# A change to a kernel

A Trainium2 kernel in raw Bass. Each change is traced through the code before it is run; then its result is given, and at the end why.

## The inputs

From the reference program:

~~~python
kernel_name = 'mk_conv_preact_d2_conv_nchw256_r2_909901'
_drawn_inputs = setup_inputs
def setup_inputs(seed: int=0):
    np.random.seed(seed)
    _w = jnp.asarray
    def _rec_inputs():
        import jax
        import jax.numpy as jnp
        _gk = jax.random.key(seed)
        x = -0.000125 + 0.9999 * jax.random.normal(jax.random.fold_in(_gk, 1), (2, 128, 128, 128), jnp.float32)
        return x
    x = _rec_inputs()
    def _L0_conv_setup():
        import jax, jax.numpy as jnp
        import numpy as np
        DIM = 128
        NUM_HEADS = 16
        WS = 8
        key = jax.random.key(seed)
        ks = jax.random.split(key, 6)
        B, C, H, W = (2, DIM, 128, 128)
        std = 1.0 / np.sqrt(C)
        x = jax.random.normal(ks[0], (B, C, H, W), dtype=jnp.float32)
        ac_w = jax.random.normal(ks[1], (C,), dtype=jnp.float32) * std
        ac_b = jax.random.normal(ks[2], (C,), dtype=jnp.float32) * 0.01
        qkv_w = jax.random.normal(ks[3], (3 * C, C), dtype=jnp.float32) * std
        proj_w = jax.random.normal(ks[4], (C, C), dtype=jnp.float32) * std
        proj_b = jax.random.normal(ks[5], (C,), dtype=jnp.float32) * 0.01
        return {'x': x, 'ac_w': ac_w, 'ac_b': ac_b, 'qkv_w': qkv_w, 'proj_w': proj_w, 'proj_b': proj_b}
    _L0_conv_all = _L0_conv_setup()
    _L0_conv_in = {k: v for k, v in _L0_conv_all.items() if k in ('ac_w', 'ac_b', 'qkv_w', 'proj_w', 'proj_b')}
    del _L0_conv_all
    def _L1_conv_setup():
        import jax, jax.numpy as jnp
        import numpy as np
        key = jax.random.key(seed)
        k1, k2, k3 = jax.random.split(key, 3)
        B, C, H, Wd = (16, 128, 56, 56)
        inp = jax.random.normal(k1, (B, C, H, Wd), dtype=jnp.float32)
        W = jax.random.normal(k2, (C, C, 3, 3), dtype=jnp.float32) / np.sqrt(C * 9)
        bias = jax.random.uniform(k3, (C, 1, 1), dtype=jnp.float32)
        return {'inp': inp, 'W': W, 'bias': bias}
    _L1_conv_all = _L1_conv_setup()
    _L1_conv_in = {k: v for k, v in _L1_conv_all.items() if k in ('W', 'bias')}
    del _L1_conv_all
    return {'x': x, 'L0_conv_ac_w': _L0_conv_in['ac_w'], 'L0_conv_ac_b': _L0_conv_in['ac_b'], 'L0_conv_qkv_w': _L0_conv_in['qkv_w'], 'L0_conv_proj_w': _L0_conv_in['proj_w'], 'L0_conv_proj_b': _L0_conv_in['proj_b'], 'L1_conv_W': _L1_conv_in['W'], 'L1_conv_bias': _L1_conv_in['bias']}
def setup_inputs(seed=0):
    import zlib
    import numpy as np
    out = dict(_drawn_inputs(seed))
    spreads = {}
    factors = {'L0_conv_ac_b': 40.345, 'L0_conv_proj_b': 5.661}
    for name, (base, spread) in spreads.items():
        noise = np.random.default_rng([zlib.crc32(name.encode()), seed]).standard_normal(out[name].shape)
        drawn = base * np.exp(spread * noise) if base else spread * noise
        out[name] = jnp.asarray(drawn.astype(out[name].dtype))
    for name, factor in factors.items():
        out[name] = (out[name] * factor).astype(out[name].dtype)
    return out
~~~

## The kernel

This version passes the check below. Parts that the changes do not touch are left out, as marked.

~~~python
from contextlib import ExitStack
import concourse.bass as bass
from concourse import mybir
F32 = mybir.dt.float32
F16 = mybir.dt.float16
ALU = mybir.AluOpType
ACT = mybir.ActivationFunctionType
AX = mybir.AxisListType
P = 128
BATCH = 2
C = 128
SIDE = 128
PIX = SIDE * SIDE
HEADS, HD, WS = 16, 8, 8
WIN = WS * WS
GROUPS, GC = 32, 4
EPS = 1e-5
UW = 8
UT = UW * WIN
UCOL = UW * WS
ACROSS = SIDE // UCOL
UNITS = PIX // UT
HG, HJ = 4, 4
PAIRS = UW // 2
PARTS = 3
ROWS = HJ * HD * PARTS
MROWS = 2 * HJ
HP = HEADS // 2
VC = 4 * HD
BUFS = 3
G_MAX = 6.0
PAIR_MAX = 4096.0
# ... lines 33 to 35 left out
CROWS = 8
CUNITS = SIDE // CROWS
HALO = CROWS + 2
WIDE = SIDE + 2
TAPS = 9
CHUNK = 4
AHEAD = 4
# ... lines 43 to 48 stand in the diff
            return ctx.enter_context(nc.sbuf_tensor(name, shape, dt))
        img = sb("img", [P, SIDE, SIDE])
        q_stack = sb("q_stack", [P, BUFS, HG, UT], F16)
        k_stack = sb("k_stack", [P, BUFS, HG, HJ, UT], F16)
        v_ext = sb("v_ext", [P, BUFS, UW, HP, VC])
# ... lines 54 to 60 left out
        ident = sb("ident", [P, P])
        share = sb("share", [P, P])
        ones = sb("ones", [2, P])
        vecs = sb("vecs", [P, 4])
        st = sb("st", [P, UNITS, 6])
        sc = sb("sc", [P, 24])
        cf = sb("cf", [P, 12])
# ... lines 68 to 76 stand in the diff
        probs = part(1024, 2 * 512).rearrange("p (s t) -> p s t", s=2)
# ... lines 78 to 88 stand in the diff
        c_out = [part(4096 + i * 1024, 1024).rearrange("p (r c) -> p r c", r=CROWS) for i in range(2)]
        raw_qkv = part(0, 384).rearrange("p (t c) -> p t c", t=3)
        raw_proj = part(384, 256).rearrange("p (a c r) -> p a c r", a=2, c=4)
        raw_conv = part(640, C * TAPS).rearrange("p (i k) -> p i k", k=TAPS)
        ps = ctx.enter_context(nc.psum_tensor("ps", [P, 8, 512], F32))
        S_B, ST_B, PV_B, GA, GB = 0, 2, 4, 6, 7
        m4 = sb("m4", [P, HJ])
        names = {}
        def sem(name, per=1):
            s = ctx.enter_context(nc.semaphore(name))
            names[name] = (s, per)
            return s
        aff_done = sem("aff_done"); gpre_done = sem("gpre_done"); g32_done = sem("g32_done")
        g_hi_done = sem("g_hi_done", 2); g_lo_done = sem("g_lo_done", 2)
        q_done = sem("q_done"); k_done = sem("k_done"); v_done = sem("v_done", 2)
# ... lines 104 to 150 stand in the diff
            with eng.Fori(0, (CUNITS - 4) // 2) as t:
                one(t * 2 + 1, 1, False, False)
                one(t * 2 + 2, 0, False, False)
            for t in range(CUNITS - 3, CUNITS):
                one(t, t % 2, False, t == CUNITS - 1)
        def key_major(row, by_window=False):
            if by_window:
                return row.rearrange("p (w k) -> p k w", w=UW)
            return row.rearrange("p (k w) -> p k w", w=UW)
        def peeled(i, k):
            return isinstance(i, int) and i == k
        def before_last(t):
            return 1 if peeled(t, CUNITS - 2) else 0
        def v_heads(bank, parity):
# ... lines 165 to 171 stand in the diff
            sp.dma_start(raw_qkv, qkv_w.rearrange("(t d) c -> d t c", t=3)).then_inc(w_in, 16)
            for a in range(2):
                sp.dma_start(raw_proj[:, a, :, 0:2 * HD], proj_w[:, a * 64:(a + 1) * 64].rearrange("o (c r) -> o c r", r=16)).then_inc(w_in, 16)
            sp.dma_start(raw_conv, conv_w.rearrange("o i h w -> o i (h w)")).then_inc(w_in, 16)
            for i, v in enumerate((ac_w, ac_b, proj_b)):
                sp.dma_start(vecs[:, i:i + 1], v.rearrange("(c a) -> c a", a=1)).then_inc(w_in, 16)
# ... lines 178 to 183 stand in the diff
                    if "B" in on:
                        d, mb = n + 2, (m + 2) % BUFS
                        after(sp, stack_in, d - 1)
                        for s in (q_lo_done, q_hi_done, k_hi_done, k_lo_done):
                            after(sp, s, d)
                        both = stackd[mb].rearrange("a r s t -> r a s t")
                        sp.dma_start(both[:, :, 0:2, :], qk[:, :, :].rearrange("p (a s) t -> p a s t", s=2)).then_inc(qk_sent, 16)
                        sp.dma_start(both[:, :, 2, :], qk[:, 1:3, :]).then_inc(qk_sent, 16)
                        after(sp, qk_sent, d)
# ... lines 193 to 198 stand in the diff
                            sp.dma_start(k_stack[n_r * j:n_r * j + n_r, mb, :, j, :], k_rows[j]).then_inc(stack_in, 16)
                    if "C" in on:
                        d, mb = n + 1, (m + 1) % BUFS
                        after(sp, m_in, d - 1)
                        after(sp, m_hi_done, d)
                        after(sp, m_lo_done, d)
                        sp.dma_start(maxd[mb], m_pair[:, :, :]).then_inc(m_sent, 16)
                        after(sp, m_sent, d)
                        after(sp, st_done, d - BUFS)
                        sp.dma_start(q_stack[ROWS:ROWS + MROWS, mb, :, :].rearrange("r g (p t) -> r (g p) t", p=PAIRS),
                                     maxd[mb].rearrange("(a j) s t -> (j s) a t", j=HJ)).then_inc(m_in, 16)
                iterations(sp, b, one)
                def conv_one(t, par, top, bottom):
                    n = t + b * CUNITS
                    row = t * CROWS
# ... lines 214 to 229 left out
        def _(pool):
# ... lines 231 to 243 left out
            g.affine_select(out=ident[:, :], in_=ident[:, :], compare_op=ALU.not_equal, fill=1.0,
                            base=0, pattern=[[-1, P]], channel_multiplier=1).then_inc(pool_set, 1)
            pool.wait_ge(pool_set, 7)
            sv = share[:, :].rearrange("p (a c) -> p a c", c=GC)
            g.affine_select(out=sv, in_=sv, compare_op=ALU.is_ge, fill=0.0,
                            base=0, pattern=[[-GC, GROUPS], [0, GC]], channel_multiplier=1).then_inc(pool_set, 1)
            pool.wait_ge(pool_set, 8)
            mv = m4[ROWS:P, :]
            g.affine_select(out=mv, in_=mv, compare_op=ALU.is_ge, fill=0.0,
                            base=0, pattern=[[-2, HJ]], channel_multiplier=1).then_inc(pool_set, 1)
            pool.wait_ge(pool_set, 9)
            g.affine_select(out=sv, in_=sv, compare_op=ALU.is_ge, fill=0.0,
                            base=GC - 1, pattern=[[GC, GROUPS], [0, GC]], channel_multiplier=-1).then_inc(pool_set, 1)
            pool.wait_ge(pool_set, 10)
            g.affine_select(out=mv, in_=mv, compare_op=ALU.is_ge, fill=0.0,
                            base=1, pattern=[[2, HJ]], channel_multiplier=-1).then_inc(pool_set, 1)
            pool.wait_ge(pool_set, 11)
            g.memset(k_stack[:, :, :, :, :].bitcast(F32), 0.0).then_inc(pool_set, 1)
# ... lines 262 to 287 stand in the diff
                    after(pool, cev_done, n)
                    g.tensor_tensor(c_out[par][:, :, :], c_out[par][:, :, :],
                                    img[:, bass.ds(t * CROWS, CROWS), :], ALU.add).then_inc(cadd_done, 1)
                conv_units(pool, b, conv_one)
        @block.scalar
        def _(act):
            a = nc.scalar
            for n in COUNTED:
                s, per = names[n]
                act.sem_inc(s, AHEAD * per)
# ... lines 298 to 300 left out
            act.wait_ge(pe_step, 3)
            a.copy(w_hi[:, :, :], ps[:, 0, 0:3 * P].rearrange("p (t d) -> p t d", t=3)).then_inc(act_step, 1)
            act.wait_ge(pe_step, 4)
            a.copy(pw[:, :, :], ps[:, 1, 0:2 * P].rearrange("p (t d) -> p t d", t=2)).then_inc(act_step, 1)
            for j in range(3):
                k0, k1 = 4 * j, min(4 * j + 4, TAPS)
                act.wait_ge(pe_step, 5 + j)
# ... lines 308 to 313 stand in the diff
                        after(act, st_done, n, w + 1)
# ... lines 315 to 347 stand in the diff
                            act.wait_ge(coef_ready, 2 * b + 1)
# ... lines 349 to 369 stand in the diff
                    n = t + b * CUNITS
                    def high(t, n, par, r0, r1):
                        after(act, conv_done, n - 2)
                        a.activation(cx_hi[par][:, r0:r1, 1:1 + SIDE], img[:, bass.ds(t * CROWS - 1 + r0, r1 - r0), :],
                                     ACT.Identity, scale=cf[:, C_SLOPE:C_SLOPE + 1], bias=cf[:, C_OFF:C_OFF + 1]).then_inc(chi_done, 1)
                    if top:
                        act.wait_ge(coef_ready, 2 * b + 2)
# ... lines 377 to 379 left out
                    for c in range(2):
                        after(act, conv_done, n, c + 1)
                        after(act, out_done, n - 2)
                        a.activation(c_out[par][:, CHUNK * c:CHUNK * c + CHUNK, :],
                                     ps[:, 2 * par + c, :].rearrange("p (r c) -> p r c", r=CHUNK), ACT.Identity,
                                     scale=ws[:, R_CONV:R_CONV + 1], bias=vecs[:, 3:4]).then_inc(cev_done, 1)
                conv_units(act, b, conv_one)
        @block.vector
        def _(dve):
            v = nc.vector
            chain = [0]
            def link(ins):
                chain[0] += 1
                ins.then_inc(dve_step, 1)
                dve.wait_ge(dve_step, chain[0])
            dve.wait_ge(w_in, 16 * 8)
            v.tensor_reduce(am[:, 0:1], raw_qkv, AX.XY, ALU.max, apply_absolute_value=True).then_inc(amax_done, 1)
            v.tensor_reduce(am[:, 1:2], raw_conv, AX.XY, ALU.max, apply_absolute_value=True).then_inc(amax_done, 1)
            dve.wait_ge(pe_step, 1)
            link(v.tensor_reduce(am[0:2, 2:3], ps[0:2, 0, 0:P], AX.X, ALU.max))
            dve.wait_ge(pool_set, 7)
            v.tensor_scalar(am[0:2, 4:6], ident[0:2, 0:2], am[0:2, 2:3], None, ALU.mult).then_inc(diag_done, 1)
            dve.wait_ge(pe_step, 2)
            link(v.tensor_scalar(am[:, 6:8], ps[:, 0, 0:2], TINY, None, ALU.max))
            link(v.reciprocal(ws[:, 6:8], am[:, 6:8]))
            for col, src, f in ((S_QKV, ws[:, 6:7], QKV_SCALE), (S_CONV, ws[:, 7:8], CONV_SCALE),
                                (R_QKV, am[:, 6:7], 1.0 / QKV_SCALE), (R_CONV, am[:, 7:8], 1.0 / CONV_SCALE)):
# ... lines 407 to 412 stand in the diff
            for i in range(UNITS):
                dve.wait_ge(x_in[i // 8], 16)
                last = v.bn_stats(st[:, i, :], flat[:, i * UT:(i + 1) * UT])
            link(last)
            def norm(k):
# ... lines 418 to 420 left out
                v.bn_aggr(sc[:, 0:2], st[:, :, :].rearrange("p u s -> p (u s)")).then_inc(aggr_done, 1)
# ... lines 422 to 425 left out
                v.tensor_tensor(dev, t1, var, ALU.add).then_inc(dev_done, 1)
                dve.wait_ge(gvar_done, k + 1)
                v.tensor_scalar(gv, ps[:, GA, 1:2], EPS, None, ALU.add).then_inc(var_done, 1)
# ... lines 429 to 436 left out
            for c in range(3):
                if c == 0:
                    dve.wait_ge(act_step, 1)
                    link(v.tensor_tensor(w_lo[:, :, :], ps[:, 0, 0:3 * P].rearrange("p (t d) -> p t d", t=3), w_hi[:, :, :], ALU.subtract))
                k0, k1 = 4 * c, min(4 * c + 4, TAPS)
# ... lines 442 to 448 stand in the diff
            for b in range(BATCH):
                gm, r, t0, t1 = norm(2 * b)
                link(v.tensor_tensor(t0, r, vecs[:, 0:1], ALU.mult))
                link(v.tensor_tensor(t1, t0, gm, ALU.mult))
                link(v.tensor_tensor(sc[:, 9:10], vecs[:, 1:2], t1, ALU.subtract))
                link(v.tensor_tensor(cf[:, A_SLOPE:A_SLOPE + 1], t0, r, ALU.mult))
                link(v.tensor_tensor(cf[:, A_OFF:A_OFF + 1], sc[:, 9:10], r, ALU.mult))
                v.tensor_copy(cf[:, A_MEAN:A_MEAN + 1], gm).then_inc(coef_ready, 1)
# ... lines 457 to 474 stand in the diff
                            if p == 0 and h == 0:
                                after(dve, mt_done, n)
                            v.tensor_reduce(m_all[:, 0, 2 * h:2 * h + 2, p, :],
                                            ps[:, S_B + h, :].rearrange("p (g j k) -> p g j k", g=2, k=WIN), AX.X,
                                            ALU.max).then_inc(max_done, 1)
# ... lines 480 to 500 stand in the diff
                        after(dve, g32_done, n + 2)
                        v.scalar_tensor_tensor(out=gpre.rearrange("p (r c) -> p r c", r=WS),
                                               in0=img[:, bass.ds(row, WS), bass.ds(col, UCOL)],
# ... lines 504 to 524 stand in the diff
                gm, r, t0, t1 = norm(2 * b + 1)
                link(v.tensor_copy(cf[:, C_SLOPE:C_SLOPE + 1], r))
                link(v.tensor_tensor(t0, gm, r, ALU.mult))
                v.tensor_scalar(cf[:, C_OFF:C_OFF + 1], t0, -1.0, None, ALU.mult).then_inc(coef_ready, 1)
                dve.wait_ge(coef_ready, 2 * b + 2)
                for buf in cx_hi + cx_lo:
                    v.memset(buf[:, :, 0:WIDE:WIDE - 1], 0.0).then_inc(pads_zero, 1)
                for buf in (cx_hi[0], cx_lo[0]):
                    v.memset(buf[:, 0, 1:1 + SIDE], 0.0).then_inc(pads_zero, 1)
                def conv_one(t, par, top, bottom):
                    n = t + b * CUNITS
                    def low(t, n, par, r0, r1):
                        rows = cx32[:, r0:r1, :]
                        after(dve, clo_done, n - 1)
                        v.tensor_scalar(rows, img[:, bass.ds(t * CROWS - 1 + r0, r1 - r0), :],
                                        cf[:, C_SLOPE:C_SLOPE + 1], cf[:, C_OFF:C_OFF + 1], ALU.mult, ALU.add).then_inc(cx_done, 1)
# ... lines 541 to 566 left out
        def _(pe):
            t_ = nc.tensor
# ... lines 569 to 594 left out
            for b in range(BATCH):
                norm(2 * b)
                def one(i, m, on):
                    n = i + b * UNITS
                    def project(which, bank, event):
                        mb = (m + 2) % BUFS
                        three(ps[:, bank, :], w_hi[:, which, :], w_lo[:, which, :],
                              g_hi[:, mb, :, 0, :], g_lo[:, mb, :, 0, :]).then_inc(event, 1)
                    def v_rows(h):
                        mb = (m + 2) % BUFS
                        bank = GA + h
                        if h == 0:
                            after(pe, q_lo_done, n + 2)
                        else:
                            after(pe, k_lo_done, n + 2)
                        for w in range(4 * h, 4 * h + 4):
                            twice = [g[:, mb, w, :, :].rearrange("p e q -> p (e q)") for g in (g_hi, g_lo)]
# ... lines 612 to 619 stand in the diff
                            after(pe, max_done, n + 1, 2 * p + h - 1)
                            for gg in range(2):
                                for w in range(2):
# ... lines 623 to 630 stand in the diff
                        after(pe, exp_done, n, w - 1)
# ... lines 632 to 639 stand in the diff
                        if w % 4 == 0:
                            after(pe, o_done, n - 1, w // 4 + 1)
                        for hp in range(HP):
                            a, c = hp // 4, hp % 4
                            col = (w % 4) * P + a * WIN
                            mm = t_.matmul(ps[32 * c:32 * c + 32, PV_B + w // 4, col:col + WIN],
                                           v_ext[:, m, w, hp, :], probs[:, w % 2, hp * WIN:(hp + 1) * WIN],
                                           start=True, stop=True)
                        mm.then_inc(pv_done, 1)
                    def output(d):
                        after(pe, o_done, d)
                        for a in range(2):
                            mm = t_.matmul(ps[:, GB, :], pw[:, a, :], o_n[:, :, a, :], start=(a == 0), stop=(a == 1))
                        mm.then_inc(proj_done, 1)
                    if "B" in on:
                        after(pe, g_hi_done, n + 2)
                        after(pe, g_lo_done, n + 2)
                        after(pe, m_lo_done, n)
# ... lines 658 to 690 stand in the diff
                    n = t + b * CUNITS
                    after(pe, chi_done, n)
                    after(pe, clo_done, n)
                    if top:
                        pe.wait_ge(pads_zero, 8 * b + 6)
                    if bottom:
                        pe.wait_ge(pads_zero, 8 * b + 8)
                    for c in range(2):
                        after(pe, cev_done, n - 2, c + 1)
                        for k in range(TAPS):
                            rows = slice(CHUNK * c + k // 3, CHUNK * c + k // 3 + CHUNK)
                            cols = slice(k % 3, k % 3 + SIDE)
                            mm = three(ps[:, 2 * par + c, :], c_hi[:, k, :], c_lo[:, k, :],
                                       cx_hi[par][:, rows, cols], cx_lo[par][:, rows, cols],
                                       first=(k == 0), last=(k == TAPS - 1))
# ... lines 706 to 726 left out
~~~

## The check

Each version is built for the chip and then run in the instruction-level simulator with its race detector on. The run must end, and the outputs must be finite and agree with the reference within bounds. A version can fail by a data race, a semaphore race, a deadlock, NaN or inf, wrong values, a read of memory that it has not written, or a refusal by the build. The simulator fills memory that was never written with NaN and refuses most reads of bytes that still belong to an earlier tile.

## Change 1, to the kernel above

~~~diff
--- before.py
+++ after.py
@@ -43,6 +43,7 @@
 def build(nc, x, ac_w, ac_b, qkv_w, proj_w, proj_b, conv_w, conv_b, out):
     stackd = nc.dram_tensor("stack_scratch", [BUFS, 2, P, PARTS, UT], F16, kind="Internal").ap()
     maxd = nc.dram_tensor("max_scratch", [BUFS, PAIRS * HEADS, 2, P], F16, kind="Internal").ap()
+    zerod = nc.dram_tensor("zero_scratch", [MROWS, HG, UT], F16, kind="Internal").ap()
     ctx = ExitStack()
     with ctx:
         def sb(name, shape, dt=F32):
@@ -68,9 +69,8 @@
         am = sb("am", [P, 8])
         ws = sb("ws", [P, 8])
         m_all = sb("m_all", [P, 2, HG, PAIRS, HJ])
-        tick = sb("tick", [P, 1])
         m_pair = sb("m_pair", [PAIRS * HEADS, 2, P], F16)
-        work = sb("work", [P, 6912])
+        work = sb("work", [P, 6656])
         def part(at, n):
             return work[:, at:at + n]
         qk = part(0, 1024).bitcast(F16).rearrange("p (s t) -> p s t", s=4)
@@ -78,11 +78,11 @@
         aff = part(2048, 512)
         gpre = part(2560, 512)
         g32 = part(3072, 512)
-        rden = part(3584, 512)
-        rsh = part(4096, 512)
+        sums = part(3584, 512)
+        guess = part(4096, 512)
+        recip = part(6144, 512)
         o_n = part(4608, 1024).rearrange("p (w a q) -> p w a q", w=UW, a=2)
         res = part(5632, 512)
-        n16 = HALO * WIDE
         cx_hi = [part(i * 652, 650).bitcast(F16).rearrange("p (r c) -> p r c", r=HALO) for i in range(2)]
         cx_lo = [part(1304 + i * 652, 650).bitcast(F16).rearrange("p (r c) -> p r c", r=HALO) for i in range(2)]
         cx32 = part(2608, HALO * SIDE).rearrange("p (r c) -> p r c", r=HALO)
@@ -104,47 +104,50 @@
         q_hi_done = sem("q_hi_done"); q_lo_done = sem("q_lo_done")
         k_hi_done = sem("k_hi_done"); k_lo_done = sem("k_lo_done")
         v_even_done = sem("v_even_done", 2); v_odd_done = sem("v_odd_done", 2)
-        qk_sent = sem("qk_sent", 32); stack_in = sem("stack_in", 80)
+        qk_sent = sem("qk_sent", 32); stack_in = sem("stack_in", 96)
         s_done = sem("s_done", 8); max_done = sem("max_done", 8)
         mt_done = sem("mt_done"); m_hi_done = sem("m_hi_done"); m_lo_done = sem("m_lo_done")
         m_sent = sem("m_sent", 16); m_in = sem("m_in", 16)
         st_done = sem("st_done", 8); exp_done = sem("exp_done", 8); pv_done = sem("pv_done", 8)
-        rden_done = sem("rden_done", 2); rsh_done = sem("rsh_done", 2); o_done = sem("o_done", 2)
+        sums_done = sem("sums_done", 2); ln_done = sem("ln_done", 2); guess_done = sem("guess_done", 2)
+        near_done = sem("near_done", 2); recip_done = sem("recip_done", 2); o_done = sem("o_done", 2)
         proj_done = sem("proj_done"); res_done = sem("res_done"); x1_done = sem("x1_done")
         bn_done = sem("bn_done")
         chi_done = sem("chi_done"); cx_done = sem("cx_done"); clo_done = sem("clo_done")
         conv_done = sem("conv_done", 2); cev_done = sem("cev_done", 2); cadd_done = sem("cadd_done")
         out_done = sem("out_done", 16); next_in = sem("next_in", 16); nbn_done = sem("nbn_done")
         settled = sem("settled")
-        w_in = sem("w_in"); x_in = [sem(f"x_in{i}") for i in range(4)]
+        zeros_out = sem("zeros_out"); w_in = sem("w_in"); x_in = [sem(f"x_in{i}") for i in range(4)]
         pool_set = sem("pool_set"); pe_step = sem("pe_step"); act_step = sem("act_step")
         dve_step = sem("dve_step"); coef_ready = sem("coef_ready"); pads_zero = sem("pads_zero")
         aggr_done = sem("aggr_done"); gmean_done = sem("gmean_done"); dev_done = sem("dev_done")
         gvar_done = sem("gvar_done"); var_done = sem("var_done"); root_done = sem("root_done")
         amax_done = sem("amax_done"); diag_done = sem("diag_done"); scaled_done = sem("scaled_done")
         COUNTED = [n for n in names if n not in (
-            "settled w_in x_in0 x_in1 x_in2 x_in3 pool_set pe_step act_step dve_step coef_ready pads_zero "
+            "settled zeros_out w_in x_in0 x_in1 x_in2 x_in3 pool_set pe_step act_step dve_step coef_ready pads_zero "
             "amax_done diag_done scaled_done aggr_done gmean_done dev_done gvar_done var_done root_done".split())]
         def after(eng, s, unit, k=None):
             name = next(n for n, (h, _) in names.items() if h is s)
             per = names[name][1]
             eng.wait_ge(s, unit * per + (AHEAD * per + (per if k is None else k)))
             if eng is nc.sync:
-                eng.sem_inc(settled, 1)
+                settle(eng)
+        def settle(eng):
+            eng.sem_inc(settled, 1)
         def pixels(u):
             return (u // ACROSS) * WS, (u % ACROSS) * UCOL
         block = ctx.enter_context(nc.Block())
         def iterations(eng, b, one):
             def active(i):
-                return {s for s, lead in (("G", 3), ("B", 2), ("C", 1), ("D", 0), ("R", -1))
+                return {s for s, lead in (("G", 3), ("B", 2), ("C", 1), ("D", 0), ("R", -1), ("X", -2))
                         if 0 <= i + lead < UNITS}
-            first, turns = 1, (UNITS - 4) // BUFS
+            first, turns = 2, (UNITS - 5) // BUFS
             for i in range(-3, first):
                 one(i, i % BUFS, active(i))
             with eng.Fori(0, turns) as t:
                 for k in range(BUFS):
                     one(t * BUFS + (first + k), (first + k) % BUFS, active(first))
-            for i in range(first + turns * BUFS, UNITS + 1):
+            for i in range(first + turns * BUFS, UNITS + 2):
                 one(i, i % BUFS, active(i))
         def conv_units(eng, b, one):
             one(0, 0, True, False)
@@ -165,7 +168,7 @@
             rows = slice(64 * parity, 64 * parity + 64)
             return ps[rows, bank, :].rearrange("p (w h e d) -> p w h e d", w=4, e=2, d=HD)[:, :, :, parity, :]
         A_SLOPE, A_OFF, A_MEAN, C_SLOPE, C_OFF = 0, 1, 2, 3, 4
-        S_QKV, S_CONV, R_QKV, R_CONV, R_EXP = 0, 1, 2, 3, 4
+        S_QKV, S_CONV, R_QKV, R_CONV, R_EXP, R_RES = 0, 1, 2, 3, 4, 5
         @block.sync
         def _(sp):
             sp.wait_ge(pool_set, 1)
@@ -178,6 +181,9 @@
             sp.dma_start(vecs[:, 3:4], conv_b.rearrange("c a b -> c (a b)")).then_inc(w_in, 16)
             for i in range(4):
                 sp.dma_start(img[:, 32 * i:32 * i + 32, :], x[0, :, 32 * i:32 * i + 32, :]).then_inc(x_in[i], 16)
+            sp.wait_ge(pool_set, 12)
+            sp.dma_start(zerod, k_stack[0:MROWS, 0, :, 0, :]).then_inc(zeros_out, 16)
+            sp.wait_ge(zeros_out, 16)
             for b in range(BATCH):
                 def one(i, m, on):
                     n = i + b * UNITS
@@ -193,6 +199,7 @@
                         after(sp, st_done, d - BUFS)
                         sp.dma_start(q_stack[0:ROWS, mb, :, :],
                                      stackd[mb, 0].rearrange("(g r) s t -> (r s) g t", g=HG)).then_inc(stack_in, 16)
+                        sp.dma_start(q_stack[ROWS:ROWS + MROWS, mb, :, :], zerod).then_inc(stack_in, 16)
                         k_rows = stackd[mb, 1].rearrange("(g j d) s t -> j (d s) g t", g=HG, j=HJ)
                         for j in range(HJ):
                             n_r = HD * PARTS
@@ -262,26 +269,35 @@
             pool.wait_ge(pool_set, 12)
             g.memset(v_ext[:, :, :, :, :], 0.0).then_inc(pool_set, 1)
             pool.wait_ge(pool_set, 13)
+            g.memset(q_stack[ROWS:P, :, :, :], 0.0).then_inc(pool_set, 1)
+            pool.wait_ge(pool_set, 14)
             ve = v_ext[:, :, :, :, :].rearrange("p m w h v -> p (m w h) v")
             g.memset(ve[0:64, :, 2 * HD:3 * HD], 1.0).then_inc(pool_set, 1)
-            pool.wait_ge(pool_set, 14)
+            pool.wait_ge(pool_set, 15)
             g.memset(ve[64:P, :, 3 * HD:4 * HD], 1.0).then_inc(pool_set, 1)
-            pool.wait_ge(pool_set, 15)
+            pool.wait_ge(pool_set, 16)
             for b in range(BATCH):
                 def one(i, m, on):
                     n = i + b * UNITS
+                    def nearness(d, h):
+                        after(pool, guess_done, d, h + 1)
+                        after(pool, o_done, d, h)
+                        g.tensor_tensor(recip, sums, guess, ALU.mult).then_inc(near_done, 1)
+                    if "X" in on:
+                        row, col = pixels(i - 2)
+                        here = img[:, bass.ds(row, WS), bass.ds(col, UCOL)]
+                        after(pool, res_done, n - 2)
+                        g.tensor_tensor(here, here, res.rearrange("p (r c) -> p r c", r=WS), ALU.add).then_inc(x1_done, 1)
                     if "R" in on:
-                        d = n - 1
-                        row, col = pixels(i - 1)
-                        here = img[:, bass.ds(row, WS), bass.ds(col, UCOL)]
-                        after(pool, res_done, d)
-                        g.tensor_tensor(here, here, res.rearrange("p (r c) -> p r c", r=WS), ALU.add).then_inc(x1_done, 1)
+                        nearness(n - 1, 1)
                     if "G" in on:
                         d, mb = n + 3, m % BUFS
                         after(pool, g_hi_done, d)
                         for e in range(2):
                             g.tensor_tensor(g_lo[:, mb, :, e, :], g32.rearrange("p (w q) -> p w q", w=UW),
                                             g_hi[:, mb, :, e, :], ALU.subtract).then_inc(g_lo_done, 1)
+                    if "D" in on:
+                        nearness(n, 0)
                 iterations(pool, b, one)
                 def conv_one(t, par, top, bottom):
                     n = t + b * CUNITS
@@ -308,6 +324,7 @@
                 a.copy(c_hi[:, k0:k1, :], ps[:, 2 + j, 0:(k1 - k0) * P].rearrange("p (t d) -> p t d", t=k1 - k0)).then_inc(act_step, 1)
             for b in range(BATCH):
                 root(2 * b)
+                act.preload_act_table_set("natural_log_exp_and_others")
                 def one(i, m, on):
                     n = i + b * UNITS
                     def exps(w):
@@ -315,33 +332,17 @@
                         after(act, pv_done, n, w - 1)
                         a.activation(probs[:, w % 2, :], ps[:, ST_B + w % 2, :], ACT.Exp,
                                      scale=ws[:, R_EXP:R_EXP + 1]).then_inc(exp_done, 1)
-                    if "B" in on:
-                        after(act, q_done, n + 2)
-                        after(act, qk_sent, n + 1)
-                        a.copy(qk[:, 1, :], ps[:, GA, :]).then_inc(q_hi_done, 1)
-                        after(act, k_done, n + 2)
-                        a.copy(key_major(qk[:, 2, :]), key_major(ps[:, GB, :], True)).then_inc(k_hi_done, 1)
-                    if "D" in on:
-                        exps(0)
-                    for h in range(2):
-                        if "B" in on:
-                            mb = (m + 2) % BUFS
-                            after(act, v_done, n + 2, h + 1)
-                            after(act, pv_done, n + 2 - BUFS)
-                            a.copy(v_ext[0:64, mb, 4 * h:4 * h + 4, :, 0:HD],
-                                   v_heads(GA + h, 0)).then_inc(v_even_done, 1)
-                        if "D" in on:
-                            exps(1 + h)
-                    if "D" in on:
-                        exps(3)
-                    if "R" in on:
-                        after(act, proj_done, n - 1)
-                        after(act, x1_done, n - 2)
-                        a.activation(res.rearrange("p (y n x) -> p n y x", y=WS, n=UW),
-                                     ps[:, GB, :].rearrange("p (n y x) -> p n y x", y=WS, n=UW), ACT.Identity,
-                                     scale=ws[:, R_QKV:R_QKV + 1], bias=vecs[:, 2:3]).then_inc(res_done, 1)
-                    if "D" in on:
-                        exps(4)
+                    def guesses(d, h):
+                        after(act, sums_done, d, h + 1)
+                        a.activation(guess, sums, ACT.Ln).then_inc(ln_done, 1)
+                        after(act, ln_done, d, h + 1)
+                        a.activation(guess, guess, ACT.Exp, scale=-1.0).then_inc(guess_done, 1)
+                    def v_even(h):
+                        mb = (m + 2) % BUFS
+                        after(act, v_done, n + 2, h + 1)
+                        after(act, pv_done, n + 2 - BUFS)
+                        a.copy(v_ext[0:64, mb, 4 * h:4 * h + 4, :, 0:HD],
+                               v_heads(GA + h, 0)).then_inc(v_even_done, 1)
                     if "G" in on:
                         row, col = pixels(i + 3)
                         if peeled(i, -3):
@@ -349,21 +350,47 @@
                         after(act, gpre_done, n + 2)
                         a.activation(aff.rearrange("p (r c) -> p r c", r=WS), img[:, bass.ds(row, WS), bass.ds(col, UCOL)],
                                      ACT.Identity, scale=cf[:, A_SLOPE:A_SLOPE + 1], bias=cf[:, A_OFF:A_OFF + 1]).then_inc(aff_done, 1)
-                    if "D" in on:
-                        exps(5)
-                    if "C" in on:
-                        after(act, mt_done, n + 1)
-                        after(act, m_sent, n)
-                        a.mul(m_pair[:, 0, :], ps[0:PAIRS * HEADS, GA, 0:P], 1.0 / PAIR_MAX).then_inc(m_hi_done, 1)
-                    if "D" in on:
-                        exps(6)
+                    if "B" in on:
+                        after(act, q_done, n + 2)
+                        after(act, qk_sent, n + 1)
+                        a.copy(qk[:, 1, :], ps[:, GA, :]).then_inc(q_hi_done, 1)
+                        after(act, k_done, n + 2)
+                        a.copy(key_major(qk[:, 2, :]), key_major(ps[:, GB, :], True)).then_inc(k_hi_done, 1)
+                    if "R" in on:
+                        guesses(n - 1, 1)
+                    if "D" in on:
+                        exps(0)
+                    if "B" in on:
+                        v_even(0)
+                    if "D" in on:
+                        exps(1)
                     if "G" in on:
                         after(act, g32_done, n + 3)
                         after(act, v_done, n)
                         for e in range(2):
                             a.copy(g_hi[:, m % BUFS, :, e, :], g32.rearrange("p (w q) -> p w q", w=UW)).then_inc(g_hi_done, 1)
                     if "D" in on:
+                        exps(2)
+                    if "B" in on:
+                        v_even(1)
+                    if "D" in on:
+                        for w in (3, 4, 5):
+                            exps(w)
+                    if "C" in on:
+                        after(act, mt_done, n + 1)
+                        after(act, m_sent, n)
+                        a.mul(m_pair[:, 0, :], ps[0:PAIRS * HEADS, GA, 0:P], 1.0 / PAIR_MAX).then_inc(m_hi_done, 1)
+                    if "D" in on:
+                        exps(6)
+                    if "R" in on:
+                        after(act, proj_done, n - 1)
+                        after(act, x1_done, n - 2)
+                        a.activation(res.rearrange("p (y n x) -> p n y x", y=WS, n=UW),
+                                     ps[:, GB, :].rearrange("p (n y x) -> p n y x", y=WS, n=UW), ACT.Identity,
+                                     scale=ws[:, R_RES:R_RES + 1], bias=vecs[:, 2:3]).then_inc(res_done, 1)
+                    if "D" in on:
                         exps(7)
+                        guesses(n, 0)
                 iterations(act, b, one)
                 root(2 * b + 1)
                 def conv_one(t, par, top, bottom):
@@ -407,6 +434,7 @@
                 link(v.tensor_scalar(ws[:, col:col + 1], src, f, None, ALU.mult))
             link(v.tensor_scalar(ws[:, 5:6], ws[:, R_QKV:R_QKV + 1], HD ** -0.5, None, ALU.mult))
             link(v.tensor_tensor(ws[:, R_EXP:R_EXP + 1], ws[:, 5:6], ws[:, R_QKV:R_QKV + 1], ALU.mult))
+            link(v.tensor_scalar(ws[:, R_RES:R_RES + 1], ws[:, R_QKV:R_QKV + 1], -1.0, None, ALU.mult))
             v.tensor_scalar(raw_qkv, raw_qkv, ws[:, S_QKV:S_QKV + 1], None, ALU.mult).then_inc(scaled_done, 1)
             v.tensor_scalar(raw_conv, raw_conv, ws[:, S_CONV:S_CONV + 1], None, ALU.mult).then_inc(scaled_done, 1)
             flat = img[:, :, :].rearrange("p r c -> p (r c)")
@@ -442,7 +470,7 @@
                 dve.wait_ge(act_step, 3 + c)
                 link(v.tensor_tensor(c_lo[:, k0:k1, :], ps[:, 2 + c, 0:(k1 - k0) * P].rearrange("p (t d) -> p t d", t=k1 - k0),
                                      c_hi[:, k0:k1, :], ALU.subtract))
-            dve.wait_ge(pool_set, 15)
+            dve.wait_ge(pool_set, 16)
             for j in range(HJ):
                 rows = k_stack[ROWS:ROWS + MROWS, :, :, j, :].rearrange("p m g t -> p (m g) t")
                 link(v.tensor_scalar(rows, rows, m4[ROWS:ROWS + MROWS, j:j + 1], None, ALU.add))
@@ -457,18 +485,24 @@
                 dve.wait_ge(coef_ready, 2 * b + 1)
                 def one(i, m, on):
                     n = i + b * UNITS
+                    def sum_rows(d, h):
+                        after(dve, pv_done, d, 4 * h + 4)
+                        after(dve, recip_done, d, h)
+                        v.stream_shuffle(sums, ps[:, PV_B + h, :], [16 + j % 16 for j in range(32)]).then_inc(sums_done, 1)
                     def divide(d, h):
-                        after(dve, pv_done, d, 4 * h + 4)
-                        after(dve, o_done, d, h)
-                        v.reciprocal(rden, ps[:, PV_B + h, :]).then_inc(rden_done, 1)
-                        after(dve, rden_done, d, h + 1)
-                        v.memset(tick[:, :], 0.0)
-                        v.stream_shuffle(rsh, rden, [16 + j % 16 for j in range(32)]).then_inc(rsh_done, 1)
-                        after(dve, rsh_done, d, h + 1)
+                        after(dve, near_done, d, h + 1)
+                        v.scalar_tensor_tensor(out=recip, in0=recip, scalar=-2.0, in1=guess,
+                                               op0=ALU.add, op1=ALU.mult).then_inc(recip_done, 1)
+                        after(dve, recip_done, d, h + 1)
                         after(dve, proj_done, d - 1)
                         v.tensor_tensor(o_n[:, 4 * h:4 * h + 4, :, :],
                                         ps[:, PV_B + h, :].rearrange("p (w a q) -> p w a q", w=4, a=2),
-                                        rsh.rearrange("p (w a q) -> p w a q", w=4, a=2), ALU.mult).then_inc(o_done, 1)
+                                        recip.rearrange("p (w a q) -> p w a q", w=4, a=2), ALU.mult).then_inc(o_done, 1)
+                    def v_odd(h):
+                        after(dve, v_done, n + 2, h + 1)
+                        after(dve, pv_done, n + 2 - BUFS)
+                        v.tensor_copy(v_ext[64:P, (m + 2) % BUFS, 4 * h:4 * h + 4, :, HD:2 * HD],
+                                      v_heads(GA + h, 1)).then_inc(v_odd_done, 1)
                     def row_max(p):
                         for h in range(2):
                             after(dve, s_done, n + 1, 2 * p + h + 1)
@@ -480,21 +514,8 @@
                     if peeled(i, 0) and b:
                         after(dve, out_done, b * CUNITS - 1)
                     if "R" in on:
-                        divide(n - 1, 1)
-                    if "B" in on:
-                        after(dve, q_hi_done, n + 2)
-                        v.tensor_tensor(qk[:, 0, :], ps[:, GA, :], qk[:, 1, :], ALU.subtract).then_inc(q_lo_done, 1)
-                        after(dve, k_hi_done, n + 2)
-                        v.tensor_tensor(key_major(qk[:, 3, :]), key_major(ps[:, GB, :], True), key_major(qk[:, 2, :]),
-                                        ALU.subtract).then_inc(k_lo_done, 1)
-                    for p in range(PAIRS):
-                        if "C" in on:
-                            row_max(p)
-                        if "B" in on and p < 2:
-                            after(dve, v_done, n + 2, p + 1)
-                            after(dve, pv_done, n + 2 - BUFS)
-                            v.tensor_copy(v_ext[64:P, (m + 2) % BUFS, 4 * p:4 * p + 4, :, HD:2 * HD],
-                                          v_heads(GA + p, 1)).then_inc(v_odd_done, 1)
+                        divide(n - 1, 0)
+                        sum_rows(n - 1, 1)
                     if "G" in on:
                         row, col = pixels(i + 3)
                         after(dve, aff_done, n + 3)
@@ -504,21 +525,42 @@
                                                scalar=cf[:, A_MEAN:A_MEAN + 1],
                                                in1=aff.rearrange("p (r c) -> p r c", r=WS),
                                                op0=ALU.subtract, op1=ALU.mult).then_inc(gpre_done, 1)
+                    if "B" in on:
+                        after(dve, q_hi_done, n + 2)
+                        v.tensor_tensor(qk[:, 0, :], ps[:, GA, :], qk[:, 1, :], ALU.subtract).then_inc(q_lo_done, 1)
+                        after(dve, k_hi_done, n + 2)
+                        v.tensor_tensor(key_major(qk[:, 3, :]), key_major(ps[:, GB, :], True), key_major(qk[:, 2, :]),
+                                        ALU.subtract).then_inc(k_lo_done, 1)
+                    if "G" in on:
                         after(dve, gpre_done, n + 3)
                         after(dve, g_lo_done, n + 2)
                         v.tensor_scalar(g32.rearrange("p (n y x) -> p y n x", n=UW, y=WS),
                                         gpre.rearrange("p (y n x) -> p y n x", y=WS, n=UW),
                                         0.0, G_MAX, ALU.max, ALU.min).then_inc(g32_done, 1)
-                    if "D" in on:
-                        divide(n, 0)
+                    if "C" in on:
+                        row_max(0)
+                    if "B" in on:
+                        v_odd(0)
+                    if "C" in on:
+                        row_max(1)
+                    if "R" in on:
+                        divide(n - 1, 1)
+                    if "C" in on:
+                        row_max(2)
+                    if "B" in on:
+                        v_odd(1)
+                    if "C" in on:
+                        row_max(3)
+                    if "D" in on:
+                        sum_rows(n, 0)
                     if "C" in on:
                         after(dve, m_hi_done, n + 1)
                         v.scalar_tensor_tensor(out=m_pair[:, 1, :], in0=ps[0:PAIRS * HEADS, GA, 0:P], scalar=1.0 / PAIR_MAX,
                                                in1=m_pair[:, 0, :], op0=ALU.mult, op1=ALU.subtract).then_inc(m_lo_done, 1)
-                    if "R" in on:
-                        row, col = pixels(i - 1)
-                        after(dve, x1_done, n - 1)
-                        v.bn_stats(st[:, bass.ds(i - 1, 1), :].rearrange("p a s -> p (a s)"),
+                    if "X" in on:
+                        row, col = pixels(i - 2)
+                        after(dve, x1_done, n - 2)
+                        v.bn_stats(st[:, bass.ds(i - 2, 1), :].rearrange("p a s -> p (a s)"),
                                    img[:, bass.ds(row, WS), bass.ds(col, UCOL)]).then_inc(bn_done, 1)
                 iterations(dve, b, one)
                 after(dve, bn_done, (b + 1) * UNITS - 1)
@@ -612,8 +654,8 @@
                             o = ps[:, bank, (w % 4) * P:(w % 4 + 1) * P]
                             mm = three(o, twice[0], twice[1], w_hi[:, 2, :], w_lo[:, 2, :])
                         mm.then_inc(v_done, 1)
-                    def keys(buf, rows, g, j0, j1, w):
-                        return k_stack[rows, buf, g, j0:j1, :].rearrange("p j (k n) -> p (j k) n", n=UW)[:, :, w]
+                    def keys(buf, g, j0, j1, w):
+                        return k_stack[:, buf, g, j0:j1, :].rearrange("p j (k n) -> p (j k) n", n=UW)[:, :, w]
                     def scores(p):
                         mb = (m + 1) % BUFS
                         for h in range(2):
@@ -623,8 +665,8 @@
                                     win = 2 * p + w
                                     tok = slice(win * WIN, (win + 1) * WIN)
                                     mm = t_.matmul(ps[64 * w:64 * w + 64, S_B + h, gg * 256:gg * 256 + 256],
-                                                   q_stack[0:ROWS, mb, 2 * h + gg, tok],
-                                                   keys(mb, slice(0, ROWS), 2 * h + gg, 0, HJ, win), start=True, stop=True)
+                                                   q_stack[:, mb, 2 * h + gg, tok],
+                                                   keys(mb, 2 * h + gg, 0, HJ, win), start=True, stop=True)
                             mm.then_inc(s_done, 1)
                     def scores_t(w):
                         tok = slice(w * WIN, (w + 1) * WIN)
@@ -632,8 +674,8 @@
                         for hp in range(HP):
                             g, j = hp // 2, 2 * (hp % 2)
                             mm = t_.matmul(ps[:, ST_B + w % 2, hp * WIN:(hp + 1) * WIN],
-                                           keys(m, slice(0, ROWS + MROWS), g, j, j + 2, w),
-                                           q_stack[0:ROWS + MROWS, m, g, tok], start=True, stop=True)
+                                           keys(m, g, j, j + 2, w),
+                                           q_stack[:, m, g, tok], start=True, stop=True)
                         mm.then_inc(st_done, 1)
                     def weigh(w):
                         after(pe, exp_done, n, w + 1)
@@ -658,33 +700,50 @@
                         project(0, GA, q_done)
                         after(pe, res_done, n - 2)
                         project(1, GB, k_done)
-                    for w in range(UW):
-                        if "C" in on and w < PAIRS:
-                            if w == 0:
-                                after(pe, stack_in, n + 1)
-                            scores(w)
-                        if "D" in on:
-                            if w == 0:
-                                after(pe, m_in, n)
+                    if "C" in on:
+                        after(pe, stack_in, n + 1)
+                        scores(0)
+                    if "D" in on:
+                        after(pe, m_in, n)
+                        scores_t(0)
+                    if "C" in on:
+                        scores(1)
+                    if "D" in on:
+                        scores_t(1)
+                    if "B" in on:
+                        v_rows(0)
+                    if "D" in on:
+                        weigh(0)
+                    if "C" in on:
+                        scores(2)
+                    if "D" in on:
+                        scores_t(2)
+                        weigh(1)
+                    if "B" in on:
+                        v_rows(1)
+                    if "C" in on:
+                        scores(3)
+                    if "D" in on:
+                        for w in (3, 4, 5):
                             scores_t(w)
-                            if w > 0:
-                                weigh(w - 1)
-                        if "B" in on and w < 2:
-                            v_rows(w)
-                        if "R" in on and w == 2:
-                            if "B" in on:
-                                after(pe, v_even_done, n + 2)
-                                after(pe, v_odd_done, n + 2)
-                            output(n - 1)
-                        if "C" in on and w == 4:
-                            after(pe, max_done, n + 1)
-                            if "B" in on:
-                                after(pe, v_even_done, n + 2, 1)
-                                after(pe, v_odd_done, n + 2, 1)
-                            t_.transpose(ps[:, GA, 0:P], m_all[:, :, :, :, :].rearrange("p e g a j -> p (e g a j)"),
-                                         ident[:, :]).then_inc(mt_done, 1)
-                    if "D" in on:
-                        weigh(UW - 1)
+                            weigh(w - 1)
+                    if "R" in on:
+                        if "B" in on:
+                            after(pe, v_even_done, n + 2)
+                            after(pe, v_odd_done, n + 2)
+                        output(n - 1)
+                    if "C" in on:
+                        after(pe, max_done, n + 1)
+                        if "B" in on:
+                            after(pe, v_even_done, n + 2, 1)
+                            after(pe, v_odd_done, n + 2, 1)
+                        t_.transpose(ps[:, GA, 0:P], m_all[:, :, :, :, :].rearrange("p e g a j -> p (e g a j)"),
+                                     ident[:, :]).then_inc(mt_done, 1)
+                    if "D" in on:
+                        for w in (6, 7):
+                            scores_t(w)
+                            weigh(w - 1)
+                        weigh(7)
                 iterations(pe, b, one)
                 norm(2 * b + 1)
                 def conv_one(t, par, top, bottom):
~~~

### Trace

**Step 1. Hunks in order.**
- `zerod` is a new DRAM scratch [8, 4, 512]. `tick` and `n16` go, and `work` shrinks to 6656.
- `rden`/`rsh` become `sums` 3584, `guess` 4096 and `recip` 6144.
- `stack_in` goes to 96 per unit. New semaphores are sums, ln, guess, near, recip and `zeros_out`.
- A new stage X has lead -2; peeling changes to `first = 2`, `turns = 27 // 3`, up to `UNITS + 2`.
- SP writes zeros to `zerod`, then to `q_stack` rows 96..103 for each unit.
- Pool memsets `q_stack[96:128]` (`pool_set` now ends at 16), adds `nearness`, and moves x1 to X.
- ACT gains a table preload and `guesses`; the order of its blocks changes.
- DVE gains `R_RES`, `sum_rows`, `divide` and `v_odd`; its order changes.
- PE scores use all 128 rows, and its loop is unrolled.

**Step 2. Loop bounds.** UNITS = 32. Peeled trips are i = -3..1. The loop covers 2..28 and the tail covers 29..33. At i = 2 all six stages are active; at 28, G uses unit 31. The slot is `(first + k) % 3` for i = 3t+2+k, which matches. `pixels(i - 2)` starts at unit 0. X ends at i = 33 with unit 31. Nothing is skipped.

**Step 3. Zero rows of q.** Per unit the stack DMAs are one q, one zero and four k, so 6 × 16 = 96. `zerod` reads `k_stack` rows 0..7 after `pool_set` 12, which is the memset's count, and SP waits on `zeros_out`. Could the zeros collide with the maxima? For unit d the zero DMA waits on `st_done` d-3, so the scores_t that read the old maxima have finished. The later maximum DMA waits on `m_lo_done` d, which follows transpose, row maxima, scores and `stack_in`. Rows 104..127 are zeroed by Pool at 14; DVE waits for 16 before any `q_lo_done`, and SP's stack loads follow that. Zero times zero is finite, and rows 96..103 contribute nothing to the plain scores.

**Step 4. Reciprocal arithmetic.** `guess = exp(-ln s)`; Pool writes s·g; DVE forms (s·g - 2)·g = -1/s. The sign is undone by `R_RES = -R_QKV`. Ones columns occupy output rows 16..31 of each quadrant, and the shuffle copies these to both halves. The shuffle now reads PSUM directly; the Trainium skill's VectorE mode table gives STREAM_SHUFFLE a PSUM entry, so the source is legal. Pool touches only SBUF here.

**Step 5. The single buffers.** `sum_rows(d,h)` waits on `recip_done` (d,h), and so follows near (Pool's read) and ln (ACT's read). `guesses` follows that `sums_done`, hence the DVE read of `guess`. `nearness` waits on `o_done` (d,h) before overwriting `recip`. The ACT and DVE self-dependencies have waits on `ln_done` and `recip_done`. `o_n` waits on `proj_done` d-1. In batch 1 the DVE wait on `out_done` at i = 0 precedes `sums_done`, so `guess` does not overwrite `c_out` early. `recip` ends at 6656, inside `work`.

**Step 6. Deadlock over a middle trip n.** DVE `divide(n-1,0)` needs near from Pool's previous trip. `sum_rows(n-1,1)` needs the eighth weigh of trip n-1. ACT then makes guess 1, and Pool near 1 before g_lo. PE weigh 0 needs only o half 0. `scores(3)` waits for max count 5, after `divide(n-1,1)`, which needs no later PE work. `exps` 5 precedes the ACT wait on `mt_done`, and PE reaches the transpose without `exps(6)`. Res waits on output, before scores_t 6. No cycle appears.

**Step 7. PSUM banks GA and GB under the new order.** The q projection waits only on
`after(pe, g_hi_done, n + 2)`, `g_lo_done` n+2 and `m_lo_done` n; the k projection adds `res_done` n-2. Both banks also hold V rows from the previous trip, read by `v_even` and `v_odd`. What orders those reads before the next projection?

In a middle trip, `m_lo_done` n does. DVE issues it after `v_odd(1)`, and it waits on `m_hi_done`, issued by ACT after `v_even(1)`. That closes the middle.

Now i = -2, -1 of batch 0. At i = -2 only G and B are active. PE projects unit 0, then `v_rows(0)` into GA and `v_rows(1)` into GB. At i = -1, n = -1: `m_lo_done` needs -1+5 = 4, already met by the preset 4. `res_done` needs -3+5 = 2, also preset. What remains is g_hi and g_lo of unit 1, produced in trip -2.

Before the change, ACT put both v_even copies ahead of the g_hi copies, and DVE put both v_odd copies ahead of g32, on which g_hi waits. So g_hi of unit 1 implied that all four V reads were over.

After the change ACT runs aff, q_hi, k_hi, `v_even(0)`, g_hi, `v_even(1)`. DVE runs gpre, q_lo, k_lo, g32, `v_odd(0)`, `v_odd(1)`. The chain g32 → g_hi → g_lo → PE therefore covers `v_even(0)` alone.

**Step 8. Is another edge present?** PE waits on `v_odd_done` and on the second `v_even_done` only in front of `output` and the transpose, both later than the projections of trip -1. `v_rows(1)` waits on `k_lo_done`, which precedes v_odd on DVE. The g_lo wait on `g_hi_done` adds nothing. So `project(0, GA, ...)` of unit 1 is unordered with `v_odd(0)` of unit 0 (GA, partitions 64..127), and `project(1, GB, ...)` is unordered with `v_even(1)` and `v_odd(1)` in GB. The Trainium skill's PSUM page says TensorE writing while another engine reads one bank and quadrant is a collision, with no arbitration. At i = 0 `m_lo_done` 0 is real and closes it; in batch 1, trip -1 waits on count 31, already met in batch 0, so the hole returns.

**Step 9. Remaining places.** `output` in the tail without B: the preceding `weigh` needs exps issued on ACT after the previous res, and at i = 32 `o_done` depends on guess 1 of the same ACT trip. That is ordered. The preload's handling by the builder is not shown; left-out lines might still name `tick` or `n16`, which cannot be settled here.

**Step 10. Weighing.** The reciprocal path, zero rows and stage X hold. The reorder dropped the implied ordering for V reads on trip -1. Pool's g_lo gives those reads time to finish, so values may well come out right, but no semaphore orders them; a detector of unordered accesses should report it early in the pipeline fill. The forecast is a data race on GA/GB.

Verdict before the run: it fails with a data race (chance of passing: 17 in 100).

### Result

The version failed with a data race.

~~~text
PsumBankConflict: PSUM bank conflict (core 0): PE WRITE(ps) and the earlier DVE READ(ps) both use PSUM bank 6, partitions 64-95, and nothing orders them: the earlier instruction is DVE instruction #80 and engine PE is only synchronized with DVE instructions through #79.
Prior Instruction I-3304 : DVE TensorCopy wait:S[pv_done]>=16 out=[dt.float32@v_ext_set+393224:[[6144, 64], [32, 32], [1, 8]]] in=[dt.float32@ps_set+265224:[[4096, 64], [16, 32], [1, 8]]]  update:S[v_odd_done]++1
Current Instruction I-5093 :  PE Matmult wait:S[m_lo_done]>=4 out=[dt.float32@ps_set+3072:[[4096, 128], [1, 512]]] in=[dt.float16@g_hi_set+1024:[[3072, 128], [128, 8], [1, 64]], dt.float16@w_hi_set:[[384, 128], [1, 128]]] start_tensor_calc=True stop_tensor_calc=False tile_size=(128, 128) tile_position=(0, 0) 
~~~

## Trying a fix

Steps 7 and 8 found it. `m_lo_done>=4` marks unit 1's q projection at n = -1. `pv_done>=16` belongs to DVE #80, unit 0's `v_odd(0)` in bank 6; PE knows only #79. PE needs explicit waits on all V copies before reusing GA and GB.

~~~diff
--- before.py
+++ after.py
@@ -698,4 +698,6 @@
                         after(pe, g_lo_done, n + 2)
                         after(pe, m_lo_done, n)
+                        after(pe, v_even_done, n + 1)
+                        after(pe, v_odd_done, n + 1)
                         project(0, GA, q_done)
                         after(pe, res_done, n - 2)
~~~

Both waits cover the two copies of unit n+1, so neither GA nor GB is rewritten early. At n = -2 each asks for 8, the preset; at n = -1 each asks for 10. The awaited copies need only PE work of earlier trips, so no cycle arises. In batch 1 the counts continue. What remains is a fault hidden by the early stop, such as the table preload or the PSUM shuffle. Chance of passing: 77 in 100.

The patched version passed the check.

The pass confirms that the race is gone. It does not show what a chip does, as the patched version was not run on one. The patch cures: both new waits precede either projection, in batch 1's fill too. In trip -1 the q projection gives up overlap with the second-half V copies, which touch only `GB`; in middle trips `m_lo_done` already orders both halves. The feared preload and shuffle faults did not show.

## Why change 1 failed

The rule comes from the message and the Trainium skill's PSUM page: two engines that access one bank and quadrant at the same time collide, with no arbitration. Before the change, `g32` and `g_hi` stood behind the V copies, so PE's waits on `g_hi_done` and `g_lo_done` covered them. On a chip the harm comes when the two accesses overlap, or when the projection's write lands before the copy has read its V rows; usual timing may keep them apart and in order.

The trace in hindsight. Step 7 decided it: it compared the `g32` → `g_hi` → `g_lo` chain before and after the reorder and ran trip -1 with the preset.

Step 8's "waits on count 31" names the unit, not the wait value: for unit 31 that is 31 + 5 = 36, met by batch 0's increments. In trip -1 the transpose's line `after(pe, v_even_done, n + 2, 1)` awaits unit 0's second copy and, of unit 1, the first only, and `output` does not run in that trip. Step 1 is wrong that DVE gains `divide`: the function was there before and is rewritten.

Step 9's doubts about `tick` and `n16` rested on unprinted lines, the one about the preload on the builder's handling; the patched version's build and pass settle them for this check.

To carry over. When copies out of a PSUM bank are moved behind an instruction whose semaphore the bank's next writer waits on, directly or through other engines, check in every trip, the pipeline-fill trips included, whether any wait that is not already met by its preset or by an earlier batch's increments still covers those reads.
